# A change to a kernel

A Trainium2 kernel in raw Bass. Each change is traced through the code before it is run; then its result is given, and at the end why.

## The inputs

From the reference program:

~~~python
kernel_name = 'mk_adaln_ffn_d1_seqx_r8_919c57'
~~~

The reference program's inputs, by name, type and shape:

~~~text
x: float32 [16, 128, 128]
fside_Bx1x1024x16_0: float32 [16, 1, 128, 16]
cond_1024: float32 [16, 128]
L0_cond_W: float32 [128, 128]
L0_cond_fc_bias: float32 [128]
L0_ffn_gate_w: float32 [16, 128]
L0_ffn_up_w: float32 [16, 512, 128]
L0_ffn_up_b: float32 [16, 512]
L0_ffn_gw: float32 [16, 512, 128]
L0_ffn_gb: float32 [16, 512]
L0_ffn_down_w: float32 [16, 128, 512]
L0_ffn_down_b: float32 [16, 128]
L0_ffn_sh_gate_w: float32 [256, 128]
L0_ffn_sh_up_w: float32 [256, 128]
L0_ffn_sh_down_w: float32 [128, 256]
~~~

## The kernel

This version passes the check below.

~~~python
from contextlib import ExitStack
import concourse.bass as bass
from concourse import mybir
ALU = mybir.AluOpType
ACT = mybir.ActivationFunctionType
AX_X = mybir.AxisListType.X
F32 = mybir.dt.float32
BF16 = mybir.dt.bfloat16
I32 = mybir.dt.int32
F32R = mybir.dt.float32r
P = 128
B = 16
T = B * P
R = 16
E = 16
CAP = T * 2 // E
CT = CAP // P
F = 512
FC = F // P
SH = 256
SC = SH // P
K = P // E
CH = T // K
HB = CH // P
ROW = P + E
UPPER = [4.0 ** (6 - n) for n in range(7)]
LOWER = [4.0 ** (7 - n) / 65536 for n in range(8)]
STEPS = len(UPPER) + len(LOWER)
C_WT, C_COND, C_FCB = 0, 128, 144
C_FIRST = C_FCB + 1
C_GATE, C_ID, C_J, C_UNIT = C_FIRST, C_FIRST + 240, C_FIRST + 368, C_FIRST + 370
C_NEXT = C_UNIT + 3 * STEPS
C_N = C_NEXT + 3 * STEPS
WARM = 8
IN_STEPS, OUT_STEPS = range(0, 14), range(2, STEPS)
LOWER_STEPS = range(3, 7)
SLOTS = B - len(OUT_STEPS)
GATE_AT = P - E
B_ONES, B_HALF, B_LOW, B_IOTA = 0, P, 2 * P, 3 * P
B_BLK = B_IOTA + P * B
B_NEG = B_BLK + E * B
B_N = B_NEG + E * B
S_G, S_U, S_D = 0, SH, 2 * SH
S_N = 3 * SH
G_G, G_U, G_GB, G_UB = 0, F, 2 * F, 2 * F + FC
G_N = 2 * F + 2 * FC
def moe_program(nc, xT, fsT, cf, cb, shw, wgu, wd, down_b, out):
    ctx = ExitStack()
    with ctx:
        def sb(name, shape, dt=F32):
            return ctx.enter_context(nc.sbuf_tensor(name, shape, dt))
        def sem(name):
            return ctx.enter_context(nc.semaphore(name))
        table = nc.dram_tensor("h_and_scores", (T, ROW), F32, kind="Internal").ap()
        xT_sb = sb("xT_sb", [P, B, P])
        fsT_sb = sb("fsT_sb", [R, B, P])
        cf_sb = sb("cf_sb", [P, C_N])
        cb_sb = sb("cb_sb", [P, B_N], BF16)
        sh_sb = sb("sh_sb", [P, S_N])
        db_sb = sb("db_sb", [P, E, P])
        wgu_sb = [sb(f"wgu{i}", [P, G_N]) for i in range(4)]
        wd_sb = [sb(f"wd{i}", [P, FC, P]) for i in range(2)]
        biasT = sb("biasT", [P, B])
        weff = sb("weff", [P, B, P])
        hT = sb("hT", [P, T])
        hrow = sb("hrow", [P, B, ROW])
        score = sb("score", [P, CH])
        cand = sb("cand", [P, 3])
        place = sb("place", [P, 1])
        place4 = sb("place4", [P, 1])
        passed = sb("passed", [P, 3])
        coarse = sb("coarse", [P, CH], mybir.dt.uint16)
        fine = sb("fine", [P, CH])
        signs = sb("signs", [P, CH])
        low_half = sb("low_half", [P, CH])
        hits = sb("hits", [P, 2, CH], BF16)
        cnt = sb("cnt", [P, 3], BF16)
        warm = sb("warm", [P, P], BF16)
        spare = sb("spare", [P, 2])
        rank_cnt = sb("rank_cnt", [P, 3], BF16)
        above = sb("above", [P, CH])
        equal = sb("equal", [P, CH])
        zeros = sb("zeros", [P, CH])
        ranks = sb("ranks", [P, 2, CH])
        slot = sb("slot", [P, CH])
        second = sb("second", [P, E, B])
        row_of = sb("row_of", [P, E, B], BF16)
        parts = sb("parts", [P, CT, 4, E, B], BF16)
        sh_silu = [sb(f"sh_silu{i}", [P, SH]) for i in range(2)]
        sh_up = [sb(f"sh_up{i}", [P, SH]) for i in range(2)]
        sh_act = [sb(f"sh_act{i}", [P, SH]) for i in range(2)]
        first = sb("first", [P, B, P])
        onehot = [sb(f"onehot{i}", [P, P, B], BF16) for i in range(2)]
        parts_of = [sb(f"parts_of{i}", [P, CT * 4, B], BF16) for i in range(2)]
        idx_g = [sb(f"idx_g{i}", [P, CT], I32) for i in range(4)]
        idx_s = [sb(f"idx_s{i}", [P, CT], I32) for i in range(2)]
        rows = [sb(f"rows{i}", [P, CT, ROW]) for i in range(4)]
        weight = [sb(f"weight{i}", [P, CT]) for i in range(4)]
        x_hi = [sb(f"x_hi{i}", [P, CAP], F32R) for i in range(2)]
        x_lo = [sb(f"x_lo{i}", [P, CAP], F32R) for i in range(2)]
        w_hi = [sb(f"w_hi{i}", [P, 2 * F], F32R) for i in range(2)]
        w_lo = [sb(f"w_lo{i}", [P, 2 * F], F32R) for i in range(2)]
        silu = sb("silu", [P, FC, CAP])
        act_sb = [sb(f"act{i}", [P, FC, CAP]) for i in range(2)]
        y_raw = sb("y_raw", [P, CT, P])
        y_sb = [sb(f"y{i}", [P, CT, P]) for i in range(2)]
        down_banks = ctx.enter_context(nc.psum_tensor("down_banks", [P, CT, 512], F32))
        bank = [None if i in (1, 2) else ctx.enter_context(nc.psum_tensor(f"bank{i}", [P, 512], F32))
                for i in range(8)]
        bank[1:3] = down_banks[:, 0, :], down_banks[:, 1, :]
        WT = cf_sb[:, C_WT:C_WT + P]
        ident = cf_sb[:, C_ID:C_ID + P]
        token, token_neg = cf_sb[:, C_J:C_J + 1], cf_sb[:, C_J + 1:C_J + 2]
        ones = cb_sb[:, B_ONES:B_ONES + P]
        half = cb_sb[:, B_HALF:B_HALF + P]
        halves = score[:].bitcast(mybir.dt.uint16).rearrange("p (c two) -> p c two", two=2)
        lower = cb_sb[:, B_LOW:B_LOW + P]
        iota = cb_sb[:, B_IOTA:B_IOTA + P * B].rearrange("p (m b) -> p m b", b=B)
        block_neg = cb_sb[:, B_NEG:B_NEG + E * B].rearrange("p (e b) -> p e b", e=E)
        block_at = cb_sb[:, B_BLK:B_BLK + E * B].rearrange("p (e b) -> p e b", b=B)
        ld_fs, ld_wt, ld_cf, ld_cb, warm_ready = (
            sem("ld_fs"), sem("ld_wt"), sem("ld_cf"), sem("ld_cb"), sem("warm_ready"))
        ld_x = [sem(f"ld_x{g}") for g in range(4)]
        ld_sh, ld_db = sem("ld_sh"), sem("ld_db")
        ld_wgu = [sem(f"ld_wgu{i}") for i in range(4)]
        ld_wd = [sem(f"ld_wd{i}") for i in range(2)]
        bias_ready, lowrank_ready, weff_ready = sem("bias_ready"), sem("lowrank_ready"), sem("weff_ready")
        y_ready, h_ready, hrow_T, hrow_ready = sem("y_ready"), sem("h_ready"), sem("hrow_T"), sem("hrow_ready")
        logits_ready, score_ready, scoreT, hscore_ready = (
            sem("logits_ready"), sem("score_ready"), sem("scoreT"), sem("hscore_ready"))
        counted, counted_act, summed, cand_ready, fine_ready, low_ready, coarse_ready = (
            sem("counted"), sem("counted_act"), sem("summed"), sem("cand_ready"), sem("fine_ready"), sem("low_ready"),
            sem("coarse_ready"))
        sh_gu, sh_up_ready, sh_act_ready, sh_down, first_ready = (
            sem("sh_gu"), sem("sh_up_ready"), sem("sh_act_ready"), sem("sh_down"), sem("first_ready"))
        rank_counted, offs_ready, slot_ready, slotT, chain = (
            sem("rank_counted"), sem("offs_ready"), sem("slot_ready"), sem("slotT"), sem("chain"))
        parts_ready, pool_turn, second_ready = sem("parts_ready"), sem("pool_turn"), sem("second_ready")
        act_turn = sem("act_turn")
        table_done = [sem(f"table_done{i}") for i in range(2)]
        first_done = [sem(f"first_done{i}") for i in range(2)]
        onehot_ready, idx_summed, idx_ready = sem("onehot_ready"), sem("idx_summed"), sem("idx_ready")
        gathered = [sem(f"gathered{i}") for i in range(4)]
        idx_kept, parts_of_ready = sem("idx_kept"), sem("parts_of_ready")
        scattered = [sem(f"scattered{i}") for i in range(2)]
        xin_T, x_hi_ready, x_lo_ready = sem("xin_T"), sem("x_hi_ready"), sem("x_lo_ready")
        w_hi_ready, w_lo_ready = sem("w_hi_ready"), sem("w_lo_ready")
        gu_ready, silu_ready, act_ready = sem("gu_ready"), sem("silu_ready"), sem("act_ready")
        down_ready, y_read, y_done = sem("down_ready"), sem("y_read"), sem("y_done")
        def loads(s, e, slots=2):
            return e // slots * s + s
        UNROLL = 4
        TURNS = (E - 4) // UNROLL
        sh_bank = [bank[1], bank[7]]
        def shared_behind(n, finish, start):
            if n in OUT_STEPS:
                finish(OUT_STEPS.index(n))
            if n in IN_STEPS:
                start(IN_STEPS.index(n))
        def shared_slot(n, finish, start):
            if len(OUT_STEPS) + n < B:
                finish(len(OUT_STEPS) + n)
            if len(IN_STEPS) + n < B:
                start(len(IN_STEPS) + n)
        block = ctx.enter_context(nc.Block())
        @block.sync
        def _(sp):
            sp.dma_start(fsT_sb[:], fsT).then_inc(ld_fs, 16)
            for g in range(4):
                sp.dma_start(xT_sb[:, 4 * g:4 * g + 4, :], xT[:, 4 * g:4 * g + 4, :]).then_inc(ld_x[g], 16)
            sp.dma_start(cf_sb[:, C_FIRST:], cf[:, C_FIRST:]).then_inc(ld_cf, 16)
            sp.dma_start(cb_sb[:], cb).then_inc(ld_cb, 16)
            sp.dma_start(sh_sb[:], shw).then_inc(ld_sh, 16)
            for e in range(2):
                sp.dma_start(wgu_sb[e][:], wgu[e]).then_inc(ld_wgu[e], 16)
                sp.dma_start(wd_sb[e][:], wd[e]).then_inc(ld_wd[e], 16)
            for e in range(2, 4):
                sp.dma_start(wgu_sb[e][:], wgu[e]).then_inc(ld_wgu[e], 16)
            sp.dma_start(db_sb[:], down_b.partition_broadcast(P)).then_inc(ld_db, 16)
            sp.wait_ge(hrow_ready, 4)
            sp.wait_ge(hscore_ready, 1)
            trows = table.rearrange("(b p) c -> p b c", p=P)
            for n in range(2):
                sp.dma_start(trows[:, 8 * n:8 * n + 8, :], hrow[:, 8 * n:8 * n + 8, :]).then_inc(table_done[n], 16)
            orows = out.rearrange("b p c -> p b c")
            for n in range(2):
                sp.wait_ge(first_ready, 8 * n + 8)
                sp.dma_start(orows[:, 8 * n:8 * n + 8, :], first[:, 8 * n:8 * n + 8, :]).then_inc(first_done[n], 16)
            def load_gu(e, p):
                sp.wait_ge(act_ready, e * FC - 3 * FC)
                sp.dma_start(wgu_sb[p][:], wgu[bass.ds(e, 1)].rearrange("o p c -> (o p) c")).then_inc(ld_wgu[p], 16)
            def load_d(e, p):
                sp.wait_ge(down_ready, e - 1)
                sp.dma_start(wd_sb[p][:], wd[bass.ds(e, 1)].rearrange("o p c d -> (o p) c d")).then_inc(ld_wd[p], 16)
            with sp.Fori(0, TURNS) as i:
                for u in range(UNROLL):
                    load_gu(i * UNROLL + (4 + u), u)
                    load_d(i * UNROLL + (2 + u), u % 2)
            for e in range(E - 2, E):
                load_d(e, e % 2)
            for s in scattered:
                sp.wait_ge(s, 16 * CT * E // 2)
        @block.tensor
        def _(pe):
            def keep_warm(n, to=bank[7]):
                for _ in range(n):
                    pe.matmul(to[:, :], nc.const_aps.tensor(1.0, [P, P], BF16),
                              nc.const_aps.tensor(1.0, [P, 512], BF16), start=True, stop=True)
            keep_warm(WARM)
            def low_rank(g):
                for n in range(4):
                    f = fsT_sb[:, 4 * g + n, :]
                    mm = pe.matmul(bank[g][:, n * P:(n + 1) * P], f, f, start=True, stop=True)
                mm.then_inc(lowrank_ready, 1)
                keep_warm(1)
            def project(g):
                pe.wait_ge(weff_ready, g + 1)
                pe.wait_ge(ld_x[g], 16)
                for n in range(4):
                    mm = pe.matmul(bank[4 + g][:, n * P:(n + 1) * P], weff[:, 4 * g + n, :],
                                   xT_sb[:, 4 * g + n, :], start=True, stop=True)
                mm.then_inc(y_ready, 1)
            def logits(g):
                for k in range(g * 4 // HB, (g + 1) * 4 // HB):
                    pe.wait_ge(h_ready, max(HB * (k + 1), 4))
                    at = C_GATE + GATE_AT - E * k
                    mm = pe.matmul(bank[4][:, 0:CH], cf_sb[:, at:at + P], hT[:, k * CH:(k + 1) * CH],
                                   start=(k == 0), stop=(k == K - 1))
                if g == 3:
                    mm.then_inc(logits_ready, 1)
            def h_rows(g):
                for b in range(4 * g, 4 * g + 4):
                    tr = pe.transpose(bank[g][:, b % 4 * P:(b % 4 + 1) * P], hT[:, b * P:(b + 1) * P], ident)
                tr.then_inc(hrow_T, 1)
            pe.wait_ge(ld_fs, 16)
            low_rank(0)
            low_rank(1)
            project(0)
            low_rank(2)
            project(1)
            low_rank(3)
            project(2)
            pe.wait_ge(ld_cf, 16)
            logits(0)
            project(3)
            h_rows(0)
            logits(1)
            h_rows(1)
            logits(2)
            logits(3)
            h_rows(2)
            h_rows(3)
            def shared_in(t):
                if t > 1:
                    pe.wait_ge(sh_up_ready, t - 1)
                for c in range(2 * SC):
                    mm = pe.matmul(sh_bank[t % 2][:, c * P:(c + 1) * P], sh_sb[:, c * P:(c + 1) * P],
                                   hT[:, t * P:(t + 1) * P], start=True, stop=True)
                mm.then_inc(sh_gu, 1)
            def shared_out(t):
                if t:
                    pe.wait_ge(first_ready, t)
                pe.matmul(bank[2][:, 0:P], xT_sb[:, t, :], ident, start=True, stop=False)
                pe.wait_ge(sh_act_ready, t + 1)
                for c in range(SC):
                    mm = pe.matmul(bank[2][:, 0:P], sh_act[t % 2][:, c * P:(c + 1) * P],
                                   sh_sb[:, S_D + c * P:S_D + (c + 1) * P], start=False, stop=(c == SC - 1))
                mm.then_inc(sh_down, 1)
            def sum_counts(n):
                pe.wait_ge(counted, n + 1)
                pe.matmul(bank[0][:, 0:2], ones, cnt[:, 0:2], start=True, stop=True)
                pe.wait_ge(counted_act, n + 1)
                pe.matmul(bank[0][:, 2:3], half, cnt[:, 2:3], start=True, stop=True).then_inc(summed, 1)
            pe.wait_ge(ld_cb, 16)
            pe.wait_ge(ld_sh, 16)
            pe.wait_ge(hrow_ready, 3)
            keep_warm(4)
            pe.wait_ge(score_ready, 1)
            for h in range(HB):
                tr = pe.transpose(bank[5][:, h * P:(h + 1) * P], score[:, h * P:(h + 1) * P], ident)
            tr.then_inc(scoreT, 1)
            keep_warm(5)
            for n in range(STEPS):
                sum_counts(n)
                shared_behind(n, shared_out, shared_in)
            slot_n = iter(range(SLOTS))
            def shared_next():
                shared_slot(next(slot_n), shared_out, shared_in)
            pe.wait_ge(rank_counted, 1)
            pe.matmul(bank[0][:, 8:10], lower, rank_cnt[:, 1:3], start=True, stop=False)
            pe.matmul(bank[0][:, 8:10], ones, rank_cnt[:, 0:2], start=False, stop=True).then_inc(offs_ready, 1)
            shared_next()
            pe.wait_ge(slot_ready, 1)
            for h in range(HB):
                tr = pe.transpose(bank[3][:, h * P:(h + 1) * P], slot[:, h * P:(h + 1) * P], ident)
            tr.then_inc(slotT, 1)
            keep_warm(6, bank[6])
            def sum_indices(e, p, ahead):
                pe.wait_ge(onehot_ready, e + 1)
                pe.wait_ge(parts_of_ready, e + 1)
                if ahead:
                    pe.wait_ge(idx_ready, e)
                for b in range(B):
                    mm = pe.matmul(bank[0][:, 0:4 * CT], onehot[p][:, :, b],
                                   parts_of[p][:, :, b],
                                   start=(b == 0), stop=(b == B - 1))
                mm.then_inc(idx_summed, 1)
            def transpose_rows(e, slot, ahead):
                pe.wait_ge(gathered[slot], loads(16 * CT, e, 4))
                if ahead:
                    pe.wait_ge(x_lo_ready, e)
                for c in range(CT):
                    tr = pe.transpose(bank[3][:, c * P:(c + 1) * P], rows[slot][:, c, 0:P], ident)
                tr.then_inc(xin_T, 1)
            def gate_up(e, p, ahead):
                pe.wait_ge(x_lo_ready, e + 1)
                pe.wait_ge(w_lo_ready, e * 2 + 2)
                for f in range(FC):
                    if ahead:
                        pe.wait_ge(act_ready, e * FC + (f + 1 - FC))
                    for n in range(2):
                        w = slice(n * F + f * P, n * F + (f + 1) * P)
                        to = bank[4 + f][:, n * CAP:(n + 1) * CAP]
                        pe.matmul(to, w_hi[p][:, w], x_hi[p][:], start=True, stop=False)
                        pe.matmul(to, w_hi[p][:, w], x_lo[p][:], start=False, stop=False)
                        mm = pe.matmul(to, w_lo[p][:, w], x_hi[p][:], start=False, stop=True)
                    mm.then_inc(gu_ready, 1)
            def down(e, p, ahead, by_tile=False):
                pe.wait_ge(ld_wd[p], loads(16, e))
                if ahead:
                    pe.wait_ge(y_read, e)
                for f in range(FC):
                    pe.wait_ge(act_ready, e * FC + (f + 1))
                    for c in range(CT):
                        mm = pe.matmul(down_banks[:, c, 0:P], act_sb[p][:, f, c * P:(c + 1) * P],
                                       wd_sb[p][:, f, :], start=(f == 0), stop=(f == FC - 1))
                        if by_tile and f == FC - 1:
                            mm.then_inc(down_ready, 1)
                if not by_tile:
                    mm.then_inc(down_ready, 1)
            def expert(e, p, next_slot):
                transpose_rows(e + 1, next_slot, True)
                gate_up(e, p, True)
                sum_indices(e + 3, 1 - p, True)
                down(e, p, True)
            sum_indices(0, 0, False)
            shared_next()
            keep_warm(2, bank[6])
            sum_indices(1, 1, True)
            shared_next()
            keep_warm(4, bank[6])
            sum_indices(2, 0, True)
            keep_warm(4, bank[6])
            transpose_rows(0, 0, False)
            pe.wait_ge(sh_up_ready, B)
            gate_up(0, 0, False)
            transpose_rows(1, 1, True)
            sum_indices(3, 1, True)
            pe.wait_ge(first_ready, B)
            down(0, 0, False)
            with pe.Fori(0, TURNS) as i:
                for u in range(UNROLL):
                    expert(i * UNROLL + (1 + u), (1 + u) % 2, (2 + u) % 4)
            for e in range(E - 3, E):
                if e + 1 < E:
                    transpose_rows(e + 1, (e + 1) % 4, True)
                gate_up(e, e % 2, True)
                down(e, e % 2, True, e == E - 1)
        @block.scalar
        def _(act):
            act.dma_start(cf_sb[:, 0:C_FIRST], cf[:, 0:C_FIRST]).then_inc(ld_wt, 16)
            act.wait_ge(warm_ready, 1)
            act.activation(spare[:, 0:1], warm[:, 0:1], ACT.Gelu)
            act.wait_ge(bias_ready, 1)
            for b in range(B):
                if b % 4 == 0:
                    act.wait_ge(y_ready, b // 4 + 1)
                act.activation(hT[:, b * P:(b + 1) * P], bank[4 + b // 4][:, b % 4 * P:(b % 4 + 1) * P],
                               ACT.Gelu, bias=biasT[:, b:b + 1]).then_inc(h_ready, 1)
            def upper_weights(e, n, p, slot, ahead):
                if n == 0:
                    act.wait_ge(ld_wgu[slot], loads(16, e, 4))
                    if ahead:
                        act.wait_ge(gu_ready, e * FC - FC)
                act.activation(w_hi[p][:, n * F:(n + 1) * F], wgu_sb[slot][:, n * F:(n + 1) * F], ACT.Copy
                               ).then_inc(w_hi_ready, 1)
            for n in range(2):
                upper_weights(0, n, 0, 0, False)
            act.wait_ge(logits_ready, 1)
            act.activation(score[:], bank[4][:, 0:CH], ACT.Sigmoid).then_inc(score_ready, 1)
            act.wait_ge(score_ready, 1)
            def second_part():
                act.wait_ge(second_ready, 1)
                act.activation(parts[:, 1, 2], second[:], ACT.Copy, scale=token).then_inc(parts_ready, 1)
                act.activation(parts[:, 0, 2], second[:], ACT.Copy, scale=token_neg).then_inc(parts_ready, 1)
            def count_third(n):
                act.wait_ge(cand_ready, n + 1)
                if n:
                    act.wait_ge(summed, n)
                if n == 1:
                    act.wait_ge(coarse_ready, 1)
                if n == len(UPPER):
                    act.wait_ge(fine_ready, 1)
                with nc.allow_low_precision(reason="integers up to 256"):
                    data = (coarse[:] if n else halves[:, :, 1]) if n < len(UPPER) else fine[:]
                    act.activation(signs[:], data, ACT.Sign,
                                   bias=cand[:, 2:3], accum_out=cnt[:, 2:3]).then_inc(counted_act, 1)
            def shared_read(t):
                act.wait_ge(sh_gu, t + 1)
                if t > 1:
                    act.wait_ge(sh_act_ready, t - 1)
                act.activation(sh_silu[t % 2][:], sh_bank[t % 2][:, 0:SH], ACT.Silu)
                act.activation(sh_up[t % 2][:], sh_bank[t % 2][:, SH:2 * SH], ACT.Copy).then_inc(sh_up_ready, 1)
            def shared_y(t):
                act.wait_ge(sh_down, t + 1)
                act.activation(first[:, t, :], bank[2][:, 0:P], ACT.Copy).then_inc(first_ready, 1)
            count_third(0)
            act.activation(coarse[:], halves[:, :, 1], ACT.Copy).then_inc(coarse_ready, 1)
            act.activation(spare[:, 1:2], warm[:, 0:1], ACT.Silu)
            act.activation(low_half[:], halves[:, :, 0], ACT.Copy, scale=1.0 / 65536).then_inc(low_ready, 1)
            for n in range(1, STEPS):
                count_third(n)
                shared_behind(n - 1, shared_y, shared_read)
                if n == 1:
                    act.wait_ge(scoreT, 1)
                    act.activation(hrow[:, :, P:ROW].rearrange("p (k h) e -> p h k e", h=HB),
                                   bank[5][:, 0:CH].rearrange("p (h k e) -> p h k e", h=HB, k=K), ACT.Copy
                                   ).then_inc(hscore_ready, 1)
            def copy_parts(e, p, ahead):
                if ahead:
                    act.wait_ge(idx_summed, e - 1)
                    act.sem_inc(act_turn, 1)
                act.activation(parts_of[p][:], parts[:, :, :, bass.ds(e, 1), :].rearrange(
                    "p n q o b -> p (n q o) b"), ACT.Copy).then_inc(parts_of_ready, 1)
            shared_behind(STEPS - 1, shared_y, shared_read)
            for n in range(2):
                upper_weights(1, n, 1, 1, False)
            for n in range(SLOTS):
                if n == 1:
                    second_part()
                    act.wait_ge(parts_ready, 6)
                    copy_parts(0, 0, False)
                    copy_parts(1, 1, False)
                shared_slot(n, shared_y, shared_read)
            copy_parts(2, 0, True)
            def read_rows(e, p, slot, ahead):
                act.wait_ge(gathered[slot], loads(16 * CT, e, 4))
                act.activation(weight[slot][:],
                               rows[slot][:, :, bass.ds(P + e, 1)].rearrange("p c o -> p (c o)"), ACT.Copy)
                act.wait_ge(xin_T, e + 1)
                if ahead:
                    act.wait_ge(gu_ready, e * FC - FC)
                act.activation(x_hi[p][:], bank[3][:, 0:CAP], ACT.Copy).then_inc(x_hi_ready, 1)
            def silus(e, p, slot, ahead):
                for f in range(FC):
                    act.wait_ge(gu_ready, e * FC + (f + 1))
                    if ahead:
                        act.wait_ge(act_ready, e * FC + (f + 1 - FC))
                    act.activation(silu[:, f, :], bank[4 + f][:, 0:CAP], ACT.Silu,
                                   bias=wgu_sb[slot][:, G_GB + f:G_GB + f + 1]).then_inc(silu_ready, 1)
            def keep_indices(e, p, slot):
                act.wait_ge(idx_ready, e + 1)
                act.wait_ge(scattered[p], e // 2 * (16 * CT))
                act.activation(idx_s[p][:], idx_g[slot][:], ACT.Copy).then_inc(idx_kept, 1)
            def scaled(e, p, slot):
                act.wait_ge(y_read, e + 1)
                for c in range(CT):
                    y = act.activation(y_sb[p][:, c, :], y_raw[:, c, :], ACT.Copy,
                                       scale=weight[slot][:, c:c + 1])
                y.then_inc(y_done, 1)
            read_rows(0, 0, 0, False)
            silus(0, 0, 0, False)
            copy_parts(3, 1, True)
            read_rows(1, 1, 1, False)
            keep_indices(0, 0, 0)
            upper_weights(2, 0, 0, 2, True)
            read_rows(2, 0, 2, True)
            scaled(0, 0, 0)
            with act.Fori(0, TURNS) as i:
                for u in range(UNROLL):
                    e = i * UNROLL + (1 + u)
                    copy_parts(e + 3, u % 2, True)
                    silus(e, 1 - u % 2, (1 + u) % 4, True)
                    keep_indices(e, 1 - u % 2, (1 + u) % 4)
                    upper_weights(e + 1, 1, u % 2, (2 + u) % 4, True)
                    upper_weights(e + 2, 0, 1 - u % 2, (3 + u) % 4, True)
                    read_rows(e + 2, 1 - u % 2, (3 + u) % 4, True)
                    scaled(e, 1 - u % 2, (1 + u) % 4)
            for e in range(E - 3, E):
                silus(e, e % 2, e % 4, True)
                keep_indices(e, e % 2, e % 4)
                if e + 1 < E:
                    upper_weights(e + 1, 1, (e + 1) % 2, (e + 1) % 4, True)
                if e + 2 < E:
                    upper_weights(e + 2, 0, e % 2, (e + 2) % 4, True)
                    read_rows(e + 2, e % 2, (e + 2) % 4, True)
                if e + 1 < E:
                    scaled(e, e % 2, e % 4)
            for c in range(CT):
                act.wait_ge(y_read, E + c)
                act.activation(y_sb[1][:, c, :], y_raw[:, c, :], ACT.Copy, scale=weight[3][:, c:c + 1]
                               ).then_inc(y_done, 1)
        @block.gpsimd
        def _(pool):
            def shared_mul(t, p, ahead):
                pool.wait_ge(sh_up_ready, t + 1)
                if ahead:
                    pool.wait_ge(sh_down, t - 1)
                pool.tensor_tensor(sh_act[p][:], sh_silu[p][:], sh_up[p][:], ALU.mult).then_inc(sh_act_ready, 1)
            pool.memset(parts[:, 1, 0:2], 0.0)
            pool.wait_ge(ld_cb, 16)
            pool.tensor_copy(parts[:, 0, 1], block_at).then_inc(parts_ready, 1)
            for t in range(2):
                shared_mul(t, t, False)
            with pool.Fori(1, len(IN_STEPS) // 2) as i:
                for u in range(2):
                    shared_mul(i * 2 + u, u, True)
            pool.wait_ge(second_ready, 1)
            pool.tensor_tensor(parts[:, 1, 3], second[:], block_at, ALU.mult).then_inc(parts_ready, 1)
            pool.tensor_tensor(parts[:, 0, 3], second[:], block_neg, ALU.mult).then_inc(parts_ready, 1)
            shared_mul(B - 2, 0, True)
            def gather(e, slot, ahead):
                pool.wait_ge(idx_ready, e + 1)
                if ahead:
                    pool.wait_ge(x_hi_ready, e - 3)
                pool.sem_inc(pool_turn, 1)
                for c in range(CT):
                    pool.indirect_dma_start(rows[slot][:, c, :], None, table,
                                            bass.IndirectOffsetOnAxis(ap=idx_g[slot][:, c:c + 1], axis=0)
                                            ).then_inc(gathered[slot], 16)
            def add_rows(p, c):
                pool.indirect_dma_start(out.rearrange("b p c -> (b p) c"),
                                        bass.IndirectOffsetOnAxis(ap=idx_s[p][:, c:c + 1], axis=0),
                                        y_sb[p][:, c, :], None, compute_op=ALU.add).then_inc(scattered[p], 16)
            def scatter(e, p):
                pool.wait_ge(y_done, e + 1)
                pool.wait_ge(scattered[1 - p], (e + 1) // 2 * (16 * CT))
                pool.sem_inc(pool_turn, 1)
                for c in range(CT):
                    add_rows(p, c)
            for n in range(2):
                pool.wait_ge(table_done[n], 16)
            gather(0, 0, False)
            shared_mul(B - 1, 1, True)
            gather(1, 1, False)
            gather(2, 2, False)
            gather(3, 3, False)
            for n in range(2):
                pool.wait_ge(first_done[n], 16)
            scatter(0, 0)
            with pool.Fori(0, TURNS) as i:
                for u in range(UNROLL):
                    gather(i * UNROLL + (4 + u), u, True)
                    scatter(i * UNROLL + (1 + u), (1 + u) % 2)
            for e in range(E - 3, E - 1):
                scatter(e, e % 2)
            pool.wait_ge(scattered[0], E // 2 * (16 * CT))
            for c in range(CT):
                pool.wait_ge(y_done, E + c)
                add_rows(1, c)
        @block.vector
        def _(dve):
            linked = [0]
            def link(ins):
                linked[0] += 1
                ins.then_inc(chain, 1)
                dve.wait_ge(chain, linked[0])
            dve.memset(warm[:], 0.0).then_inc(warm_ready, 1)
            dve.memset(zeros[:], 0.0)
            dve.memset(rank_cnt[:], 0.0)
            dve.wait_ge(ld_wt, 16)
            dve.tensor_scalar(biasT[:], cf_sb[:, C_COND:C_COND + B], cf_sb[:, C_FCB:C_FCB + 1], None, ALU.add
                              ).then_inc(bias_ready, 1)
            for g in range(4):
                dve.wait_ge(lowrank_ready, g + 1)
                dve.scalar_tensor_tensor(weff[:, 4 * g:4 * g + 4, :],
                                         bank[g][:, :].rearrange("p (b o) -> p b o", b=4), 1.0 / (P * R),
                                         WT[:, None, :].broadcast_to([P, 4, P]), ALU.mult, ALU.add
                                         ).then_inc(weff_ready, 1)
            for g in range(4):
                dve.wait_ge(hrow_T, g + 1)
                dve.tensor_copy(hrow[:, 4 * g:4 * g + 4, 0:P], bank[g][:, :].rearrange("p (b o) -> p b o", b=4)
                                ).then_inc(hrow_ready, 1)
            def lower_weights(e, n, p, slot):
                dve.wait_ge(w_hi_ready, e * 2 + (n + 1))
                dve.tensor_tensor(w_lo[p][:, n * F:(n + 1) * F], wgu_sb[slot][:, n * F:(n + 1) * F],
                                  w_hi[p][:, n * F:(n + 1) * F], ALU.subtract).then_inc(w_lo_ready, 1)
            dve.wait_ge(ld_cf, 16)
            link(dve.tensor_copy(cand[:], cf_sb[:, C_NEXT:C_NEXT + 3]))
            dve.engine_nop().then_inc(cand_ready, 1)
            dve.wait_ge(ld_cb, 16)
            dve.tensor_scalar(parts[:, 0, 0], block_at, 0.0, token, ALU.mult, ALU.add).then_inc(parts_ready, 1)
            dve.wait_ge(score_ready, 1)
            for n in range(STEPS):
                upper = n < len(UPPER)
                data = (coarse[:] if n else halves[:, :, 1]) if upper else fine[:]
                first_step = n in (0, len(UPPER))
                last_step = n in (len(UPPER) - 1, STEPS - 1)
                if n == 1:
                    dve.wait_ge(coarse_ready, 1)
                for j in range(2):
                    c = dve.tensor_scalar(hits[:, j, :], data, cand[:, j:j + 1], -CH / 2, ALU.is_ge, ALU.add,
                                          accum_out=cnt[:, j:j + 1])
                c.then_inc(counted, 1)
                if not first_step:
                    link(dve.tensor_scalar(place4[:], place[:], 4.0, None, ALU.mult))
                if n in LOWER_STEPS:
                    m = LOWER_STEPS.index(n)
                    w = slice(m * F // 2, (m + 1) * F // 2)
                    dve.wait_ge(w_hi_ready, m // 2 + 1)
                    part = dve.tensor_tensor(w_lo[0][:, w], wgu_sb[0][:, w], w_hi[0][:, w], ALU.subtract)
                    if m % 2:
                        part.then_inc(w_lo_ready, 1)
                dve.wait_ge(summed, n + 1)
                link(dve.tensor_scalar(passed[:], bank[0][:, 0:3], float(CAP - T // 2),
                                       0.0 if first_step else place4[:], ALU.is_ge, ALU.add,
                                       accum_out=place[:]))
                if not last_step:
                    unit = C_UNIT + 3 * n
                    nxt = C_NEXT + 3 * (n + 1)
                    dve.scalar_tensor_tensor(cand[:], cf_sb[:, unit:unit + 3], place[:],
                                             cf_sb[:, nxt:nxt + 3], ALU.mult, ALU.add).then_inc(cand_ready, 1)
                    dve.wait_ge(cand_ready, n + 2)
                elif upper:
                    dve.wait_ge(low_ready, 1)
                    dve.scalar_tensor_tensor(fine[:], coarse[:], place[:], low_half[:], ALU.subtract,
                                             ALU.add).then_inc(fine_ready, 1)
                    nxt = C_NEXT + 3 * (n + 1)
                    dve.tensor_copy(cand[:], cf_sb[:, nxt:nxt + 3]).then_inc(cand_ready, 1)
                    dve.wait_ge(cand_ready, n + 2)
            link(dve.tensor_scalar(place4[:], place[:], LOWER[-1], None, ALU.mult))
            dve.tensor_scalar(above[:], fine[:], place4[:], None, ALU.is_gt)
            link(dve.tensor_scalar(equal[:], fine[:], place4[:], None, ALU.is_equal))
            dve.tensor_tensor_scan(ranks[:, 0, :], above[:], zeros[:], 0.0, ALU.add, ALU.add)
            link(dve.tensor_tensor_scan(ranks[:, 1, :], equal[:], zeros[:], 0.0, ALU.add, ALU.add))
            dve.tensor_copy(rank_cnt[:, 1:3], ranks[:, :, CH - 1]).then_inc(rank_counted, 1)
            dve.wait_ge(offs_ready, 1)
            dve.scalar_tensor_tensor(above[:], ranks[:, 0, :], bank[0][:, 8:9], above[:], ALU.add, ALU.mult)
            link(dve.scalar_tensor_tensor(equal[:], ranks[:, 1, :], bank[0][:, 9:10], equal[:], ALU.add, ALU.mult))
            dve.tensor_tensor(slot[:], above[:], equal[:], ALU.add).then_inc(slot_ready, 1)
            lower_weights(1, 0, 1, 1)
            dve.wait_ge(slotT, 1)
            at = bank[3][:, 0:CH].rearrange("p (b e) -> p e b", e=E)
            dve.tensor_scalar(second[:], at, float(P), None, ALU.is_gt).then_inc(second_ready, 1)
            dve.wait_ge(second_ready, 1)
            link(dve.scalar_tensor_tensor(row_of[:], second[:], -float(P), at, ALU.mult, ALU.add))
            def one_hot(e, p, ahead):
                if ahead:
                    dve.wait_ge(idx_summed, e - 1)
                dve.tensor_tensor(onehot[p][:], iota, row_of[:, bass.ds(e, 1), :].broadcast_to([P, P, B]),
                                  ALU.is_equal).then_inc(onehot_ready, 1)
            def indices(e, slot, ahead):
                dve.wait_ge(idx_summed, e + 1)
                if ahead:
                    dve.wait_ge(gathered[slot], loads(16 * CT, e - 4, 4))
                    dve.wait_ge(idx_kept, e - 3)
                pair = bank[0][:, 0:4 * CT].rearrange("p (n q) -> p n q", q=4)
                with nc.allow_low_precision(reason="token numbers"):
                    dve.tensor_reduce(idx_g[slot][:], pair, AX_X, ALU.add).then_inc(idx_ready, 1)
            def gated(e, p, slot, ahead):
                if ahead:
                    dve.wait_ge(down_ready, e - 1)
                for f in range(FC):
                    dve.wait_ge(silu_ready, e * FC + (f + 1))
                    dve.scalar_tensor_tensor(act_sb[p][:, f, :], bank[4 + f][:, CAP:2 * CAP],
                                             wgu_sb[slot][:, G_UB + f:G_UB + f + 1], silu[:, f, :],
                                             ALU.add, ALU.mult).then_inc(act_ready, 1)
            def lower_rows(e, p):
                dve.wait_ge(x_hi_ready, e + 1)
                dve.tensor_tensor(x_lo[p][:], bank[3][:, 0:CAP], x_hi[p][:], ALU.subtract).then_inc(x_lo_ready, 1)
            def biased(e):
                dve.wait_ge(down_ready, e + 1)
                dve.wait_ge(y_done, e)
                dve.tensor_tensor(y_raw[:], down_banks[:, :, 0:P],
                                  db_sb[:, bass.ds(e, 1), :].broadcast_to([P, CT, P]), ALU.add
                                  ).then_inc(y_read, 1)
            one_hot(0, 0, False)
            lower_weights(1, 1, 1, 1)
            indices(0, 0, False)
            one_hot(1, 1, False)
            one_hot(2, 0, True)
            indices(1, 1, False)
            one_hot(3, 1, True)
            indices(2, 2, False)
            dve.wait_ge(ld_db, 16)
            lower_rows(0, 0)
            gated(0, 0, 0, False)
            indices(3, 3, False)
            lower_rows(1, 1)
            biased(0)
            with dve.Fori(0, TURNS) as i:
                for u in range(UNROLL):
                    e = i * UNROLL + (1 + u)
                    p = (1 + u) % 2
                    one_hot(e + 3, 1 - p, True)
                    lower_rows(e + 1, 1 - p)
                    lower_weights(e + 1, 0, 1 - p, (2 + u) % 4)
                    gated(e, p, (1 + u) % 4, True)
                    lower_weights(e + 1, 1, 1 - p, (2 + u) % 4)
                    indices(e + 3, u, True)
                    biased(e)
            for e in range(E - 3, E):
                if e + 1 < E:
                    lower_rows(e + 1, 1 - e % 2)
                    lower_weights(e + 1, 0, 1 - e % 2, (e + 1) % 4)
                gated(e, e % 2, e % 4, True)
                if e + 1 < E:
                    lower_weights(e + 1, 1, 1 - e % 2, (e + 1) % 4)
                if e + 1 < E:
                    biased(e)
            dve.wait_ge(y_done, E - 1)
            for c in range(CT):
                dve.wait_ge(down_ready, E + c)
                dve.tensor_tensor(y_raw[:, c, :], down_banks[:, c, 0:P], db_sb[:, E - 1, :], ALU.add
                                  ).then_inc(y_read, 1)
def kernel(x, fside_Bx1x1024x16_0, cond_1024, L0_cond_W, L0_cond_fc_bias, L0_ffn_gate_w, L0_ffn_up_w, L0_ffn_up_b,
           L0_ffn_gw, L0_ffn_gb, L0_ffn_down_w, L0_ffn_down_b, L0_ffn_sh_gate_w, L0_ffn_sh_up_w, L0_ffn_sh_down_w):
    import ml_dtypes
    import numpy as np
    import concourse.bacc as bacc
    from concourse.bass_utils import run_bass_kernel_spmd
    f32 = np.float32
    p = np.arange(P)
    cf = np.zeros((P, C_N), f32)
    cf[:, C_WT:C_WT + P] = np.transpose(L0_cond_W)
    cf[:, C_COND:C_COND + B] = np.transpose(cond_1024)
    cf[:, C_FCB] = L0_cond_fc_bias
    cf[:, C_GATE + GATE_AT:C_GATE + GATE_AT + E] = np.transpose(L0_ffn_gate_w)
    cf[:, C_ID:C_ID + P] = np.eye(P)
    cf[:, C_J] = p
    cf[:, C_J + 1] = -p
    for n in range(STEPS):
        unit = (UPPER + LOWER)[n]
        half = 0.5 if n < len(UPPER) else 0.5 / 65536
        cf[:, C_UNIT + 3 * n:C_UNIT + 3 * n + 3] = unit, unit, -unit
        cf[:, C_NEXT + 3 * n:C_NEXT + 3 * n + 3] = unit, 2 * unit, half - 3 * unit
    cb = np.zeros((P, B_N), f32)
    same = p[:, None] % E == p[None, :] % E
    cb[:, B_ONES:B_ONES + P] = same
    cb[:, B_HALF:B_HALF + P] = 0.5 * same
    cb[:, B_LOW:B_LOW + P] = same & (p[:, None] // E < p[None, :] // E)
    cb[:, B_IOTA:B_IOTA + P * B] = np.repeat(p + 1, B)
    cb[:, B_BLK:B_BLK + E * B] = np.tile((P * np.arange(B)).reshape(K, HB).T.ravel(), E)
    cb[:, B_NEG:B_NEG + E * B] = -cb[:, B_BLK:B_BLK + E * B]
    cb = cb.astype(ml_dtypes.bfloat16)
    def down_layout(w):
        h = w.shape[-1]
        v = np.swapaxes(np.asarray(w), -1, -2)
        v = v.reshape(v.shape[:-2] + (h // P, P, P))
        return np.ascontiguousarray(np.moveaxis(v, -3, -2))
    def bias_layout(v):
        return np.moveaxis(np.asarray(v).reshape(E, FC, P), 1, 2)
    arrays = {
        "xT": np.ascontiguousarray(np.transpose(x, (2, 0, 1))),
        "fsT": np.ascontiguousarray(np.transpose(np.asarray(fside_Bx1x1024x16_0)[:, 0], (2, 0, 1))),
        "cf": cf,
        "cb": cb,
        "shw": np.concatenate([np.transpose(L0_ffn_sh_gate_w), np.transpose(L0_ffn_sh_up_w),
                               down_layout(L0_ffn_sh_down_w).reshape(P, SH)], axis=1),
        "wgu": np.concatenate([np.swapaxes(np.asarray(L0_ffn_gw), 1, 2), np.swapaxes(np.asarray(L0_ffn_up_w), 1, 2),
                               bias_layout(L0_ffn_gb), bias_layout(L0_ffn_up_b)], axis=2),
        "wd": down_layout(L0_ffn_down_w),
        "down_b": np.ascontiguousarray(L0_ffn_down_b),
    }
    nc = bacc.Bacc("TRN2", target_bir_lowering=False, num_devices=1)
    args = [nc.dram_tensor(f"in_{n}", a.shape, mybir.dt.from_np(a.dtype), kind="ExternalInput").ap()
            for n, a in arrays.items()]
    out = nc.dram_tensor("out_0", (B, P, P), F32, kind="ExternalOutput").ap()
    moe_program(nc, *args, out)
    r = run_bass_kernel_spmd(nc, [{f"in_{n}": a for n, a in arrays.items()}], core_ids=[0])
    return r.results[0]["out_0"]
~~~

## The check

Each version is built for the chip and then run in the instruction-level simulator with its race detector on. The run must end, and the outputs must be finite and agree with the reference within bounds. A version can fail by a data race, a semaphore race, a deadlock, NaN or inf, wrong values, a read of memory that it has not written, or a refusal by the build. The simulator fills memory that was never written with NaN and refuses most reads of bytes that still belong to an earlier tile.

## Change 1, to the kernel above

~~~diff
--- before.py
+++ after.py
@@ -24,7 +24,7 @@
 HB = CH // P
 ROW = P + E
 UPPER = [4.0 ** (6 - n) for n in range(7)]
-LOWER = [4.0 ** (7 - n) / 65536 for n in range(8)]
+LOWER = [4.0 ** (7 - n) for n in range(8)]
 STEPS = len(UPPER) + len(LOWER)
 C_WT, C_COND, C_FCB = 0, 128, 144
 C_FIRST = C_FCB + 1
@@ -67,14 +67,17 @@
         score = sb("score", [P, CH])
         cand = sb("cand", [P, 3])
         place = sb("place", [P, 1])
+        coarse_at = sb("coarse_at", [P, 1])
         place4 = sb("place4", [P, 1])
         passed = sb("passed", [P, 3])
         coarse = sb("coarse", [P, CH], mybir.dt.uint16)
-        fine = sb("fine", [P, CH])
+        fine = sb("fine", [P, CH], mybir.dt.uint16)
+        higher = sb("higher", [P, CH], BF16)
+        same = sb("same", [P, CH], BF16)
+        goal = sb("goal", [P, 1])
         signs = sb("signs", [P, CH])
-        low_half = sb("low_half", [P, CH])
         hits = sb("hits", [P, 2, CH], BF16)
-        cnt = sb("cnt", [P, 3], BF16)
+        cnt = sb("cnt", [P, 4], BF16)
         warm = sb("warm", [P, P], BF16)
         spare = sb("spare", [P, 2])
         rank_cnt = sb("rank_cnt", [P, 3], BF16)
@@ -128,9 +131,9 @@
         y_ready, h_ready, hrow_T, hrow_ready = sem("y_ready"), sem("h_ready"), sem("hrow_T"), sem("hrow_ready")
         logits_ready, score_ready, scoreT, hscore_ready = (
             sem("logits_ready"), sem("score_ready"), sem("scoreT"), sem("hscore_ready"))
-        counted, counted_act, summed, cand_ready, fine_ready, low_ready, coarse_ready = (
-            sem("counted"), sem("counted_act"), sem("summed"), sem("cand_ready"), sem("fine_ready"), sem("low_ready"),
-            sem("coarse_ready"))
+        counted, counted_act, summed, cand_ready, fine_ready, coarse_ready, higher_ready, higher_summed = (
+            sem("counted"), sem("counted_act"), sem("summed"), sem("cand_ready"), sem("fine_ready"),
+            sem("coarse_ready"), sem("higher_ready"), sem("higher_summed"))
         sh_gu, sh_up_ready, sh_act_ready, sh_down, first_ready = (
             sem("sh_gu"), sem("sh_up_ready"), sem("sh_act_ready"), sem("sh_down"), sem("first_ready"))
         rank_counted, offs_ready, slot_ready, slotT, chain = (
@@ -267,6 +270,9 @@
                                    sh_sb[:, S_D + c * P:S_D + (c + 1) * P], start=False, stop=(c == SC - 1))
                 mm.then_inc(sh_down, 1)
             def sum_counts(n):
+                if n == len(UPPER):
+                    pe.wait_ge(higher_ready, 1)
+                    pe.matmul(bank[3][:, 0:1], ones, cnt[:, 3:4], start=True, stop=True).then_inc(higher_summed, 1)
                 pe.wait_ge(counted, n + 1)
                 pe.matmul(bank[0][:, 0:2], ones, cnt[:, 0:2], start=True, stop=True)
                 pe.wait_ge(counted_act, n + 1)
@@ -417,7 +423,6 @@
             count_third(0)
             act.activation(coarse[:], halves[:, :, 1], ACT.Copy).then_inc(coarse_ready, 1)
             act.activation(spare[:, 1:2], warm[:, 0:1], ACT.Silu)
-            act.activation(low_half[:], halves[:, :, 0], ACT.Copy, scale=1.0 / 65536).then_inc(low_ready, 1)
             for n in range(1, STEPS):
                 count_third(n)
                 shared_behind(n - 1, shared_y, shared_read)
@@ -598,10 +603,18 @@
                 last_step = n in (len(UPPER) - 1, STEPS - 1)
                 if n == 1:
                     dve.wait_ge(coarse_ready, 1)
+                if n == len(UPPER):
+                    dve.tensor_scalar(higher[:], coarse[:], coarse_at[:], None, ALU.is_gt, ALU.add,
+                                      accum_out=cnt[:, 3:4]).then_inc(higher_ready, 1)
                 for j in range(2):
                     c = dve.tensor_scalar(hits[:, j, :], data, cand[:, j:j + 1], -CH / 2, ALU.is_ge, ALU.add,
                                           accum_out=cnt[:, j:j + 1])
                 c.then_inc(counted, 1)
+                if n == len(UPPER):
+                    dve.wait_ge(higher_summed, 1)
+                    link(dve.tensor_scalar(goal[:], bank[3][:, 0:1], -1.0, float(CAP - T // 2), ALU.mult, ALU.add))
+                if n == len(UPPER) + 1:
+                    dve.tensor_scalar(same[:], coarse[:], coarse_at[:], None, ALU.is_equal)
                 if not first_step:
                     link(dve.tensor_scalar(place4[:], place[:], 4.0, None, ALU.mult))
                 if n in LOWER_STEPS:
@@ -612,7 +625,7 @@
                     if m % 2:
                         part.then_inc(w_lo_ready, 1)
                 dve.wait_ge(summed, n + 1)
-                link(dve.tensor_scalar(passed[:], bank[0][:, 0:3], float(CAP - T // 2),
+                link(dve.tensor_scalar(passed[:], bank[0][:, 0:3], float(CAP - T // 2) if upper else goal[:],
                                        0.0 if first_step else place4[:], ALU.is_ge, ALU.add,
                                        accum_out=place[:]))
                 if not last_step:
@@ -622,15 +635,14 @@
                                              cf_sb[:, nxt:nxt + 3], ALU.mult, ALU.add).then_inc(cand_ready, 1)
                     dve.wait_ge(cand_ready, n + 2)
                 elif upper:
-                    dve.wait_ge(low_ready, 1)
-                    dve.scalar_tensor_tensor(fine[:], coarse[:], place[:], low_half[:], ALU.subtract,
-                                             ALU.add).then_inc(fine_ready, 1)
+                    dve.scalar_tensor_tensor(fine[:], coarse[:], place[:], halves[:, :, 0], ALU.is_equal,
+                                             ALU.mult).then_inc(fine_ready, 1)
+                    dve.tensor_copy(coarse_at[:], place[:])
                     nxt = C_NEXT + 3 * (n + 1)
                     dve.tensor_copy(cand[:], cf_sb[:, nxt:nxt + 3]).then_inc(cand_ready, 1)
                     dve.wait_ge(cand_ready, n + 2)
-            link(dve.tensor_scalar(place4[:], place[:], LOWER[-1], None, ALU.mult))
-            dve.tensor_scalar(above[:], fine[:], place4[:], None, ALU.is_gt)
-            link(dve.tensor_scalar(equal[:], fine[:], place4[:], None, ALU.is_equal))
+            dve.scalar_tensor_tensor(above[:], fine[:], place[:], higher[:], ALU.is_gt, ALU.add)
+            link(dve.scalar_tensor_tensor(equal[:], fine[:], place[:], same[:], ALU.is_equal, ALU.mult))
             dve.tensor_tensor_scan(ranks[:, 0, :], above[:], zeros[:], 0.0, ALU.add, ALU.add)
             link(dve.tensor_tensor_scan(ranks[:, 1, :], equal[:], zeros[:], 0.0, ALU.add, ALU.add))
             dve.tensor_copy(rank_cnt[:, 1:3], ranks[:, :, CH - 1]).then_inc(rank_counted, 1)
@@ -731,9 +743,8 @@
     cf[:, C_J + 1] = -p
     for n in range(STEPS):
         unit = (UPPER + LOWER)[n]
-        half = 0.5 if n < len(UPPER) else 0.5 / 65536
         cf[:, C_UNIT + 3 * n:C_UNIT + 3 * n + 3] = unit, unit, -unit
-        cf[:, C_NEXT + 3 * n:C_NEXT + 3 * n + 3] = unit, 2 * unit, half - 3 * unit
+        cf[:, C_NEXT + 3 * n:C_NEXT + 3 * n + 3] = unit, 2 * unit, 0.5 - 3 * unit
     cb = np.zeros((P, B_N), f32)
     same = p[:, None] % E == p[None, :] % E
     cb[:, B_ONES:B_ONES + P] = same
~~~

### Trace

1. Hunks in order.
- `LOWER` becomes 16384 … 1, unscaled.
- New `coarse_at` and `goal` [P,1] f32; `fine` becomes uint16; new `higher` and `same` bf16 [P,256]; `low_half` goes; `cnt` grows to 4 columns.
- `low_ready` goes; `higher_ready` and `higher_summed` come.
- PE at n=7 gets a matmul into `bank[3][:, 0:1]`.
- ACT loses the `low_half` copy.
- DVE gains `higher`, `goal`, `same` and `coarse_at`. The `passed` threshold, the `fine` formula and the `above`/`equal` formulas change.
- The host constants `C_NEXT` use 0.5 throughout.

2. Search arithmetic, upper half. Steps n=0..6 have units 4096 … 1 and are unchanged. With accum_out, `passed` folds its second scalar in as the start value, so `place` = 4·place + number passed. After n=6, `place` is an integer: the largest v for which at least 256 scores have coarse >= v. A sigmoid's high half is at most 0x3F80 = 16256, below 4^7 = 16384.

3. Lower half. At n=7, `cand` = `C_NEXT` of step 7 = 16384, 32768, 0.5−49152. Step 8 gives 16384·place + 4096, + 8192, and −16384·place + 0.5 − 12288. Step 14 ends with unit 1. Every number is below 65536 and exact in fp32. At n=7 `first_step` starts from 0.0, so `place` ends as a low-half integer, at most 65535. The Sign input is an integer plus 0.5 and never zero.

4. Does `fine` hold the right numbers? `(coarse == place) * halves[:, :, 0]` gives the low 16 bits where the coarse part ties and 0 elsewhere. The largest is 65535, which fits uint16 and is exact in fp32. Thresholds tested are at least 1, so masked zeros are never counted. In the Sign count they give −1, as non-hits should.

5. Is the target right? Per partition `cnt` = hits − 128; summed over the 8 partitions of an expert that is hits − 1024. The condition becomes hits − 1024 >= goal, with goal = −H + (256 − 1024), thus hits >= 256 − H. H counts coarse > `coarse_at`, fewer than 256 by the choice of v. The third column is half the Sign sum, also hits − 1024. Same scale, same goal. The `higher` count per partition is at most 256, exact in bf16.

6. Final masks. `above` = (fine > place) + higher. Where higher is 1, fine is 0 and the first term is 0, so values stay 0 or 1. `equal` = (fine == place)·same. For place = 0 the masked zeros match, but `same` removes them. A scale by `LOWER[-1]` is no longer needed, as it is 1. The ranks see the same meaning as before.

7. `coarse_at`: written by `dve.tensor_copy(coarse_at[:], place[:])`, read as a scalar pointer by `higher`. The Trainium skill warns that a DVE write read by the next op as a scalar is stale without a semaphore. Between them stand `tensor_copy(cand)…then_inc(cand_ready, 1)` and `dve.wait_ge(cand_ready, n + 2)`. The cand copy is later on the strict FIFO, and reaching 8 needs its completion. That wait also covers `fine`. `place` itself was finished by `link`. Its next write, at n=7, comes after that wait.

8. `higher` on DVE, n=7: `accum_out=cnt[:, 3:4]`, a column written only here. PE reads it after `pe.wait_ge(higher_ready, 1)`. DVE then writes columns 0:2 and ACT column 2, which are disjoint bytes. The call passes None as second scalar with ALU.add as op1; every older accumulating call passed a number. The Trainium skill does not say how the builder treats None; a sum from zero is the natural meaning. It remains a small build risk. The bf16 accumulator with bf16 output is the form of the `hits` calls, which carry no precision block.

9. `bank[3]`: who else uses it near n=7? `h_rows(3)` wrote it and DVE copied it with the fourth `hrow_ready`. PE waited only for 3, so is the fourth read ordered before the new matmul? `higher_ready` is raised by a DVE instruction far behind that copy on the same FIFO, so yes. The matmul has start=True over its own column only. The `goal` read follows `dve.wait_ge(higher_summed, 1)`. The later slot transposes wait for `slot_ready`, after goal's `link`. Meanwhile PE may write bank 0 while DVE reads bank 3: different banks. ACT reads banks 1, 7 and 2 there, and bank 5 only for the scores at n=1.

10. Deadlock around n=7. DVE finishes n=6 on summed 7, from `sum_counts(6)`. PE then does shared_out(4): first_ready 4 comes from ACT's shared_y(3) after count_third(6); sh_act_ready 5 needs shared_read(4) after count_third(5). shared_in(6) needs sh_up_ready 5, also met. PE reaches `higher_ready`, which DVE raises without needing PE beyond summed 7. The matmul raises `higher_summed`, and DVE has already issued both counts and `counted` 8. ACT's count_third(7) needs cand_ready 8, summed 7 and `fine_ready`, all raised by then. No cycle.

11. `goal` as a pointer: `link` finishes it before `passed` of n=7. From n=8 both `goal` and `place4` are pointers, both fp32, as the skill requires for two pointer scalars. Only one tensor input, in PSUM. `chain` counts stay matched because `link` numbers each call in program order.

12. `same` is issued at n=8, unlinked. The next `link` for `place4` in the same trip completes after it, long before the final `equal`. The name collides with nothing: host `same` lives in `kernel`.

13. Removed `low_ready`: both its increment and its only wait are gone. Did that wait protect something else? `halves` is read straight from `score`, guarded by `dve.wait_ge(score_ready, 1)`, and `score` is not rewritten. `coarse` has its own wait at n=1. Host `half` had no other use; the `half` view in the program is separate.

14. Operands: uint16 inputs with fp32 scalars were already used on DVE and ACT. A stride-two uint16 view starts at a 2-byte multiple. SBUF shrinks on net: 1536 bytes leave, 1024 plus small columns come. One semaphore more is net growth.

15. Weighing. Arithmetic, ordering and liveness all hold. The riskiest new access is the write and read of `bank[3][:, 0:1]` amid its other users, closed by `pe.wait_ge(higher_ready, 1)` and `dve.wait_ge(higher_summed, 1)`. What remains open is the None scalar with an accumulator, a minor doubt. The forecast is a pass.

Verdict before the run: it passes the check (chance of passing: 88 in 100).

### Result

The version passed the check.

## Why change 1 passed

A near version failed with a data race:

~~~text
PsumBankConflict: PSUM bank conflict (core 0): PE WRITE(bank0) and the earlier DVE READ(bank0) both use PSUM bank 2, partitions 0-31, and nothing orders them: the earlier instruction is DVE instruction #59 and engine PE is only synchronized with DVE instructions through #58.
Prior Instruction I-2135 : DVE TensorScalarPtr wait:S[higher_summed]>=1 out=[dt.float32@goal_set:[[1, 128], [1, 1]]] in=[dt.float32@bank0_set+3:[[512, 128], [1, 1]], -1, -768] op0=AluOpType.mult reverse0=False op1=AluOpType.add reverse1=False apply_transpose=False is_tensor_scalar_addr=False is_scalar_tensor_tensor=False is_tensor_tensor_scan=False negate_second_output=False  update:S[chain]++1
[cut]
~~~

From that version to this one:

~~~diff
--- before.py
+++ after.py
@@ -273,5 +273,5 @@
                 if n == len(UPPER):
                     pe.wait_ge(higher_ready, 1)
-                    pe.matmul(bank[0][:, 3:4], ones, cnt[:, 3:4], start=True, stop=True).then_inc(higher_summed, 1)
+                    pe.matmul(bank[3][:, 0:1], ones, cnt[:, 3:4], start=True, stop=True).then_inc(higher_summed, 1)
                 pe.wait_ge(counted, n + 1)
                 pe.matmul(bank[0][:, 0:2], ones, cnt[:, 0:2], start=True, stop=True)
@@ -613,5 +613,5 @@
                 if n == len(UPPER):
                     dve.wait_ge(higher_summed, 1)
-                    link(dve.tensor_scalar(goal[:], bank[0][:, 3:4], -1.0, float(CAP - T // 2), ALU.mult, ALU.add))
+                    link(dve.tensor_scalar(goal[:], bank[3][:, 0:1], -1.0, float(CAP - T // 2), ALU.mult, ALU.add))
                 if n == len(UPPER) + 1:
                     dve.tensor_scalar(same[:], coarse[:], coarse_at[:], None, ALU.is_equal)
~~~

The risky spot is the extra count at n = 7. PE sums `cnt[:, 3:4]`, and DVE reads the sum only after issuing both `hits` counts, the last of which raises `counted`. PE next waits for `counted` and writes `bank[0][:, 0:2]`. Nothing makes that write wait for the `goal` read.

The near version put the extra sum in `bank[0][:, 3:4]`. The message names a PE write of bank0 against DVE #59, the `goal` read, with PE synchronized only through #58. Likely #58 is the count carrying `counted`, and the write is the `bank[0][:, 0:2]` matmul. Disjoint columns do not help: by the PSUM page, and as the message applies it, two engines on one bank and quadrant need an order.

Here both lines use `bank[3][:, 0:1]`. `wait_ge(higher_summed, 1)` orders the read after its matmul. PE's next write to `bank[3]` is the slot transpose, behind `pe.wait_ge(slot_ready, 1)`, which DVE raises long after the `link` on `goal`. The earlier DVE copy out of `bank[3]` precedes `higher_ready` on the DVE queue. In the passing kernel the only DVE read of bank 0 in each trip was `passed`, and PE's next bank 0 write waits for a later `counted` or, after the last trip, for `rank_counted`. On a chip the near version could collide as the PSUM page describes; not run.

The trace in hindsight. Step 9 decided it: it follows `bank[3]` backward to the `hrow` copy and forward to the transposes behind `slot_ready`. It does not spell out that bank 0 would have been overwritten after `counted`, but its reasons close the real hazard.

Step 8 is false in "every older accumulating call passed a number": the `passed` call gives `0.0 if first_step else place4[:]`, a pointer in 13 of the 15 steps (all but n = 0 and 7). Step 9 is also loose in "start=True over its own column only": the matmul writes only that column, but by the PSUM page a first matmul clears the written-bits of the whole bank in the quadrants it writes; no accumulation group is open in `bank[3]` then, so nothing is lost. No other false step was found.

The pass settles, for builder and simulator, step 8's guess about `None` with `accum_out` and its bf16 accumulator. The chip was not run.

To carry over. When a change adds a PSUM result read by another engine inside an existing handshake, find the producer's next write to that same bank, whatever its columns, and check that its wait covers the new read.
